# A change to a kernel

A Trainium2 kernel in raw Bass. Each change is traced through the code before it is run; then its result is given, and at the end why.

## The inputs

From the reference program:

~~~python
kernel_name = 'mk_adaln_attn_ffn_d1_seqx_r4_6fad38'
~~~

The reference program's inputs, by name, type and shape:

~~~text
x: float32 [64, 64, 512]
itok_B_0_7: int32 [64]
fside_8xS_0: float32 [8, 64]
itok_B_0_6: int32 [64]
L0_cond_weights: float32 [8, 64, 64]
L0_attn_WA: float32 [512, 256]
L0_attn_bA: float32 [256]
L0_attn_WB: float32 [256, 64]
L0_attn_bB: float32 [64]
L0_attn_WC: float32 [256, 1024]
L0_attn_bC: float32 [1024]
L0_attn_WUQ: float32 [128, 2048]
L0_attn_WUK: float32 [128, 2048]
L0_attn_WUV: float32 [128, 2048]
L0_attn_WZ: float32 [2048, 512]
L0_attn_bZ: float32 [512]
L0_cond2_W: float32 [512, 512]
L0_cond2_A: float32 [8, 16, 512]
L0_cond2_Bm: float32 [8, 512, 16]
L0_cond2_scalings: float32 [8]
L0_ffn_Wg: float32 [512, 4]
L0_ffn_bg: float32 [4]
L0_ffn_W1: float32 [4, 512, 2048]
L0_ffn_W2: float32 [4, 2048, 512]
~~~

## The kernel

This version passes the check below. Parts that the changes do not touch are left out, as marked.

~~~python
from contextlib import ExitStack
import numpy as np
import concourse.bass as bass
from concourse import mybir
F32 = mybir.dt.float32
F32R = mybir.dt.float32r
BF16 = mybir.dt.bfloat16
I32 = mybir.dt.int32
U32 = mybir.dt.uint32
ALU = mybir.AluOpType
ACT = mybir.ActivationFunctionType
AX = mybir.AxisListType.X
P = 128
B, C, T = 64, 64, 512
NSUB, NADAPT, RANK = 8, 8, 16
NH, DH, DR, L = 16, 128, 64, 128
SCALE = float(np.float32((DH + DR) ** -0.5))
MASKED = -1.0e30
TC = T // P
GB = 8
NG = B // GB
GT = GB * C
NPAIR = GT // P
NU = NH // 2
NTOK = B * C
NT = NTOK // P
NE, HID = 4, 2048
CAP = NTOK // NE
NCH = CAP // P
HC = HID // P
BITS = 3
TRIALS = 30 // BITS
# ... lines 33 to 39 stand in the diff
    def rope(feature, size):
        theta = np.exp(-(feature // 2).astype(np.float32) / np.float32(size)
                       * np.log(np.float32(10000.0))).astype(np.float32)
        angle = (np.arange(1, C + 1, dtype=np.float32)[None] * theta[:, None]).astype(np.float32)
        sign = np.where(feature % 2 == 0, -1.0, 1.0).astype(np.float32)[:, None]
        return np.cos(angle), np.sin(angle) * sign
    p = np.arange(P)
    pairs = [rope(u * P + p, DR * NH) for u in range(NU)]
    cosk, sink = rope(p % DR, DR)
# ... lines 49 to 57 stand in the diff
        "trial": np.broadcast_to(trial.view(np.float32), (P, CANDS * TRIALS)),
    }
def const_table(name):
    columns = const_columns()
    return np.concatenate([columns[n] for n in TABLES[name]], 1).astype(np.float32)
def split_product(nc, out, pairs, start=True, stop=True):
    last = None
    for n, ((ah, al), (bh, bl)) in enumerate(pairs):
        nc.tensor.matmul(out, ah, bh, start=start and n == 0, stop=False)
        nc.tensor.matmul(out, ah, bl, start=False, stop=False)
        last = nc.tensor.matmul(out, al, bh, start=False, stop=stop and n == len(pairs) - 1)
    return last
def spread_weights(nc, K, dve, g, batches):
    for j in batches:
        h, n = j % 2, j // 2
        rows = slice(h * C, (h + 1) * C)
        s = dve.value_load(K["subj"][0:1, bass.ds(g * GB + j, 1)], min_val=0, max_val=NSUB - 1)
        nc.vector.tensor_copy(K["wblk"][rows, n, rows], K["wsub"][rows, bass.ds(s, 1), :].squeeze(1)
                              ).then_inc(K.sems["wblk_ready"], 1)
def absorb_weights(nc, K, A, W):
    HG = NH // 4
    with ExitStack() as ctx:
        def sb(name, shape, dt=F32):
            return ctx.enter_context(nc.sbuf_tensor(name, shape, dt))
        def bank(name):
            return ctx.enter_context(nc.psum_tensor(name, [P, 512], F32))
        def sem(name):
            return ctx.enter_context(nc.semaphore(name))
# ... lines 86 to 89 left out
        wc = sb("wc_raw", [P, 2, DR * NH])
        wb = sb("wb_raw", [P, 2, DR])
        upT = {n: sb(f"upT_{n}", [P, 2, 512]) for n in "qkv"}
        bank_t = {n: bank(f"w_t{n}") for n in "qkv"}
        bank_a = bank("w_a")
        bank_m = [bank(f"w_m{i}") for i in range(4)]
# ... lines 96 to 107 left out
        block = ctx.enter_context(nc.Block())
        wz_d = A["WZ"].rearrange("(h d) n -> d h n", d=DH)
        @block.sync
        def _(sp):
            sp.dma_start(K["always"][:, :], A["always"]).then_inc(consts_in, 16)
            def up_chunk(i):
                cols = slice(i * 4 * DH, (i + 1) * 4 * DH)
# ... lines 115 to 133 left out
        def _(act):
            with nc.allow_non_contiguous_dma(reason="a few small vectors, once"):
                act.dma_start(K["subj"][:, :], A["subj"].partition_broadcast(NSUB)).then_inc(small_in, 16)
                for h in range(2):
                    act.dma_start(K["bB"][h * DR:(h + 1) * DR, :],
                                  A["bB"].rearrange("(p o) -> p o", o=1)).then_inc(small_in, 16)
                    act.dma_start(K["wsub"][h * C:(h + 1) * C, :, :],
# ... lines 141 to 146 left out
                act.dma_start(K["attend"][:, :], A["attend"]).then_inc(small_in, 16)
# ... lines 148 to 168 left out
            nc.scalar.copy(W["WBh"][:, :, :, :],
                           wb[:, :, :].unsqueeze(2).to_broadcast([P, 2, 2, DR])).then_inc(s_hi, 1)
        @block.gpsimd
        def _(pool):
# ... lines 173 to 180 left out
            nc.gpsimd.tensor_tensor(W["WBl"][:, :, :, :],
                                    wb[:, :, :].unsqueeze(2).to_broadcast([P, 2, 2, DR]),
                                    W["WBh"][:, :, :, :].bitcast(F32), ALU.subtract).then_inc(s_lo, 1)
        @block.vector
        def _(dve):
# ... lines 186 to 191 left out
            for i in range(HG):
# ... lines 193 to 203 left out
                if i == 1:
                    dve.wait_ge(small_in, SMALL)
                    nc.vector.tensor_scalar(K["sel"][:, :], K["subj"][:, :], K.parts["part"][0:NSUB, :], None,
                                            ALU.is_equal).then_inc(zeroed, 1)
                    dve.wait_ge(zeroed, 2)
                if i in (1, 2):
                    spread_weights(nc, K, dve, 0, range((i - 1) * GB // 2, i * GB // 2))
            dve.wait_ge(sum_mm, 1)
            nc.vector.tensor_copy(K["colsum"][:, :], bank_t["k"][:, 0:4].rearrange("p (i two) -> p i two", two=2)[:, :, 0])
        @block.tensor
        def _(pe):
            def transposes(i):
                for n in "qkv":
# ... lines 217 to 221 left out
                    for j in range(4):
                        h = 4 * i + j
                        last = nc.tensor.transpose(bank_t[n][:, j * P:(j + 1) * P], up[n][:, h * P:(h + 1) * P],
                                                   K.parts["ident"])
# ... lines 226 to 228 left out
            for i in range(HG):
# ... lines 230 to 236 left out
                for j in range(4):
                    cols = slice(j * P, (j + 1) * P)
# ... lines 239 to 250 left out
            for i in range(2):
                for c in range(TC):
                    last = nc.tensor.matmul(bank_t["k"][:, 2 * i:2 * i + 2], wa[:, c, i * L:(i + 1) * L],
                                            K.parts["ones"][:, 0:2], start=c == 0, stop=c == TC - 1)
            last.then_inc(sum_mm, 1)
def lora_tiles(K):
    return (K["wblk"][:, :, :].rearrange("p n d -> p (n d)"),
            K["wsub"][:, :, :].rearrange("p n d -> p (n d)").rearrange("p (c n r) -> p c n r", c=TC, n=NADAPT))
HB = NH // 2
UB = NU // 2
STEPS = 2 * NPAIR
def attention(nc, K, A, W, out):
    with ExitStack() as ctx:
        def sb(name, shape, dt=F32):
            return ctx.enter_context(nc.sbuf_tensor(name, shape, dt))
        def bank(name):
            return ctx.enter_context(nc.psum_tensor(name, [P, 512], F32))
        def sem(name):
# ... lines 269 to 275 stand in the diff
        cond_h = nc.alloc_sbuf_tensor_at("cond_h", [P, TC, GT], F32R, offset=region)
        cond_l = nc.alloc_sbuf_tensor_at("cond_l", [P, TC, GT], F32R, offset=region + half_region)
        kv32, q32 = sb("kv32", [P, GT + C]), sb("q32", [P, GT])
        lat32 = (kv32[:, 0:GT], q32[:, :])
        lat_h, lat_l = sb("lat_h", [P, 2, GT], F32R), sb("lat_l", [P, 2, GT], F32R)
        kv_tok = sb("kv_tok", [P, GB, L])
        q_rope = sb("q_rope", [P, UB, GT])
        raw, swapped = sb("rope_raw", [P, GT]), sb("rope_swapped", [P, GT])
        lat_bias = (raw, swapped)
        bias_sel = swapped[0:NSUB, :].rearrange("n (b d) -> n b d", b=GB)
        score = sb("score", [P, HB, C])
        prob = sb("prob", [P, 2, HB, C])
        rmax, rsum, rinv = sb("rmax", [P, HB]), sb("rsum", [P, HB]), sb("rinv", [P, HB])
        wait_here = sb("wait_here", [1, 1])
        probT = sb("probT", [P, UB, P])
# ... lines 291 to 297 stand in the diff
            kvt_mm kvt_ev keys_mm qr_mm raw_ev swap_ev cos_ev sin_ev rope_done ka_mm ka_ev s_mm score_ev max_ev sub_ev
            exp_ev sum_ev inv_ev prob_ev pt_mm pt_ev mix0_mm mix1_mm mix0_hi mix1_hi mix0_lo mix1_lo wz_mm x2_ev""".split()
        S = {n: sem("at_" + n) for n in names}
        S.update((n, K.sems[n]) for n in ("x_in", "wblk_ready"))
        xres_in = K.xres_in
        x2_out = K.x2_out
        block = ctx.enter_context(nc.Block())
        x_d = A["x"].rearrange("(g n j) c t -> g (j c) n t", n=NPAIR, j=2)
        out_d = out.rearrange("(g n j) c t -> g (j c) n t", n=NPAIR, j=2)
        NR = NU + 1
        def over_groups(eng, first, body):
            first()
# ... lines 310 to 313 left out
        def _(sp):
            def first():
                pass
            def body(g, more):
# ... lines 318 to 330 left out
                for t in range(NPAIR):
                    sp.wait_ge(S["x2_ev"], g * STEPS + NPAIR + t + 1)
# ... lines 333 to 335 left out
                        sp.dma_start(x_res[:, t - 1, :], x_d[g + 1, :, t - 1, :]).then_inc(xres_in[t - 1], 16)
                if more:
                    sp.wait_ge(x2_out[1], g * 32 + 32)
                    sp.dma_start(x_res[:, NPAIR - 1, :], x_d[g + 1, :, NPAIR - 1, :]).then_inc(xres_in[NPAIR - 1], 16)
            over_groups(sp, first, body)
        @block.gpsimd
        def _(pool):
            def bias_rows(g):
                pool.wait_ge(S["rope_done"], g * NR)
                nc.gpsimd.tensor_tensor(bias_sel[:, :, :],
                                        K["sel"][:, bass.ds(g * GB, GB)].unsqueeze(2).to_broadcast([NSUB, GB, C]),
                                        K["fside"][:, :].unsqueeze(1).to_broadcast([NSUB, GB, C]),
# ... lines 348 to 357 stand in the diff
                nc.gpsimd.tensor_tensor(q_rope[:, u % UB, :].rearrange("p (b t) -> p b t", b=GB),
                                        raw[:, :].rearrange("p (b t) -> p b t", b=GB),
                                        cos.unsqueeze(1).to_broadcast([P, GB, C]), ALU.mult).then_inc(S["cos_ev"], 1)
            def gated(g, i):
                pool.wait_ge(S["inv_ev"], g * STEPS + i + 1)
                nc.gpsimd.tensor_tensor(prob[:, i % 2, :, :], prob[:, i % 2, :, :],
                                        rinv[:, :].unsqueeze(2).to_broadcast([P, HB, C]),
                                        ALU.mult).then_inc(S["prob_ev"], 1)
            def residual_bias(g, t):
                pool.wait_ge(xres_in[t], g * 16 + 16)
                nc.gpsimd.tensor_tensor(x_res[:, t, :], x_res[:, t, :], K["bZ"][:, :],
                                        ALU.add).then_inc(S["xres_biased"], 1)
            def project_front(g):
                keys_cos(g)
                for u in range(UB):
                    q_cos(g, u)
            def first():
# ... lines 375 to 399 left out
            over_groups(pool, first, body)
        @block.scalar
        def _(act):
            def latent_bias(g):
                act.wait_ge(S["bias_mm"], g + 1)
                for i in range(2):
                    nc.scalar.activation(lat_bias[i][:, :], bank_p[0][:, :], ACT.Identity, bias=K["bA"][:, i:i + 1],
                                         scale=K["colsum"][:, i:i + 1]).then_inc(S["lb_ev"], 1)
# ... lines 408 to 417 left out
            def keys_raw(g):
                act.wait_ge(S["lat_ev"], g * 2 + 2)
                act.wait_ge(S["keys_mm"], g + 1)
                nc.scalar.activation(raw[:, :], bank_p[1][:, :], ACT.Identity, bias=K["bB"][:, 0:1]
                                     ).then_inc(S["raw_ev"], 1)
            def q_raw(g, u):
                act.wait_ge(S["qr_mm"], g * NU + u + 1)
                act.wait_ge(S["swap_ev"], g * NR + u + 1)
                act.wait_ge(S["cos_ev"], g * NR + u + 1)
                nc.scalar.activation(raw[:, :], bank_p[u % 2][:, :], ACT.Identity, bias=K["bC"][:, u:u + 1]
                                     ).then_inc(S["raw_ev"], 1)
            def keys_absorbed(g, h):
                act.wait_ge(S["ka_mm"], g * NH + h + 1)
# ... lines 431 to 437 stand in the diff
                               ).then_inc(S["pt_ev"], 1)
            def mix_hi(g, i):
                for h in range(2):
                    act.wait_ge(S[("mix0_mm", "mix1_mm")[h]], g * STEPS + i + 1)
                    nc.scalar.copy(mix_h[:, i % 2, h, :, :], bank_m[h][:, :].rearrange("p (u q) -> p u q", u=UB)
                                   ).then_inc(S[("mix0_hi", "mix1_hi")[h]], 1)
            def first():
                latent_bias(0)
                for c in range(TC):
                    cond_hi(0, c)
                latent_hi(0, 0)
                latent_hi(0, 1)
                keys_raw(0)
                for u in range(UB):
                    q_raw(0, u)
                for h in range(HB):
# ... lines 454 to 458 left out
            def body(g, more):
# ... lines 460 to 465 left out
                for u in range(UB, NU):
# ... lines 467 to 495 left out
                if more:
                    keys_raw(g + 1)
                    for u in range(UB):
                        q_raw(g + 1, u)
                    for h in range(HB):
# ... lines 501 to 509 left out
            over_groups(act, first, body)
        @block.vector
        def _(dve):
# ... lines 513 to 516 left out
            def latent(g, i):
                dve.wait_ge(S["lb_ev"], g * 2 + 2)
                dve.wait_ge(S["lat_mm"], g * 2 + i + 1)
                nc.vector.tensor_tensor(lat32[i], bank_p[1 - i][:, :], lat_bias[i][:, :],
                                        ALU.add).then_inc(S["lat_ev"], 1)
            def wrap_keys(g):
                nc.vector.tensor_tensor(kv32[:, GT:GT + C], bank_p[1][:, 0:C], lat_bias[0][:, 0:C],
                                        ALU.add).then_inc(S["wrap_ev"], 1)
# ... lines 525 to 528 left out
            def turn(r, sin):
                dve.wait_ge(S["raw_ev"], r + 1)
                dve.wait_ge(S["rope_done"], r)
                nc.vector.memset(wait_here[:, :], 0.0)
                nc.vector.stream_shuffle(swapped[:, :], raw[:, :], [i ^ 1 for i in range(32)]
                                         ).then_inc(S["swap_ev"], 1)
                dve.wait_ge(S["swap_ev"], r + 1)
                v = swapped[:, :].rearrange("p (b t) -> p b t", b=GB)
                nc.vector.tensor_tensor(v, v, sin.unsqueeze(1).to_broadcast([P, GB, C]), ALU.mult
                                        ).then_inc(S["sin_ev"], 1)
                dve.wait_ge(S["sin_ev"], r + 1)
            def keys_rope(g):
                r = g * NR
# ... lines 542 to 552 stand in the diff
                dve.wait_ge(S["cos_ev"], r + 1)
                nc.vector.tensor_tensor(q_rope[:, u % UB, :], q_rope[:, u % UB, :], swapped[:, :], ALU.add
                                        ).then_inc(S["rope_done"], 1)
            def mix_lo(g, i):
                for h in range(2):
                    dve.wait_ge(S[("mix0_hi", "mix1_hi")[h]], g * STEPS + i + 1)
                    nc.vector.tensor_tensor(mix_l[:, i % 2, h, :, :], bank_m[h][:, :].rearrange("p (u q) -> p u q", u=UB),
                                            mix_h[:, i % 2, h, :, :].bitcast(F32), ALU.subtract
                                            ).then_inc(S[("mix0_lo", "mix1_lo")[h]], 1)
            def per_head(row):
                return row[:, :].unsqueeze(2).to_broadcast([P, HB, C])
            def less_max(g, i, first=False):
                n = g * STEPS + i + 1
# ... lines 566 to 574 stand in the diff
                dve.wait_ge(S["max_ev"], n)
                nc.vector.tensor_tensor(score[:, :, :], score[:, :, :], per_head(rmax),
                                        ALU.subtract).then_inc(S["sub_ev"], 1)
            def softmax_sum(g, i, first=False):
                n = g * STEPS + i + 1
                dve.wait_ge(S["exp_ev"], n)
                nc.vector.tensor_reduce(rsum[:, :], prob[:, i % 2, :, :], AX, ALU.add).then_inc(S["sum_ev"], 1)
                dve.wait_ge(S["sum_ev"], n)
                if not first:
                    dve.wait_ge(S["prob_ev"], n - 1)
                nc.vector.reciprocal(rinv[:, :], rsum[:, :]).then_inc(S["inv_ev"], 1)
            def x2_tile(g, i):
# ... lines 587 to 589 left out
                dve.wait_ge(S["wz_mm"], g * STEPS + i + 1)
                nc.vector.tensor_tensor(x_res[:, t, :], bank_o[:, :], x_res[:, t, :],
                                        ALU.add).then_inc(S["x2_ev"], 1)
# ... lines 593 to 596 left out
            def first():
# ... lines 598 to 605 left out
                for u in range(UB):
                    queries_rope(0, u)
                less_max(0, 0, first=True)
                softmax_sum(0, 0, first=True)
# ... lines 610 to 673 left out
            over_groups(dve, first, body)
        @block.tensor
        def _(pe):
            def bias_rows(g, first=False):
                pe.wait_ge(S["bias_sel_ready"], g + 1)
                if not first:
                    pe.wait_ge(S["ka_ev"], g * NH - 1)
                nc.tensor.matmul(bank_p[0][:, :], K.parts["ones"][0:NSUB, :], bias_sel[:, :, :].rearrange("n b d -> n (b d)"),
                                 start=True, stop=True).then_inc(S["bias_mm"], 1)
            def cond(g, c, first=False):
                if c == 0:
                    pe.wait_ge(S["x_in"], g * 16 + 16)
                    pe.wait_ge(S["wblk_ready"], g * GB + GB)
                    if not first:
# ... lines 688 to 703 left out
            def kv_tokens(g):
                pe.wait_ge(S["wrap_ev"], g + 1)
                for k in range(2):
                    pe.wait_ge(S["ka_ev"], g * NH + HB - 1 + k)
                    for n in range(4):
                        b = 4 * k + n
                        last = nc.tensor.transpose(bank_p[k][:, n * P:(n + 1) * P], kv32[:, b * C:b * C + P],
                                                   K.parts["ident"])
# ... lines 712 to 719 left out
            def q_rope_mm(g, u):
                if u == UB:
                    pe.wait_ge(S["kvt_ev"], g * 2 + 1)
                elif u == UB + 1:
# ... lines 724 to 726 left out
                cols = slice(u * P, (u + 1) * P)
# ... lines 728 to 730 left out
            def keys_absorbed(g, h):
                if h % HB < 2:
                    pe.wait_ge(S["raw_ev"], g * NR + h // HB * UB + 4 + h % HB)
                else:
                    pe.wait_ge(S["ka_ev"], g * NH + h - 1)
                cols = slice(h * P, (h + 1) * P)
                split_product(nc, bank_p[h % 2][:, :], [((W["Ah"][:, cols], W["Al"][:, cols]),
                                                         (lat_h[:, 0, :], lat_l[:, 0, :]))]
                              ).then_inc(S["ka_mm"], 1)
            def scores(g, i, first=False):
                hb, n = i // NPAIR, i % NPAIR
                if n == 0:
# ... lines 743 to 759 stand in the diff
                pe.wait_ge(S["pt_ev"], g * STEPS + i)
                for u in range(UB):
                    last = nc.tensor.transpose(bank_t[:, u * P:(u + 1) * P],
                                               prob[:, i % 2, 2 * u:2 * u + 2, :].rearrange("p h k -> p (h k)"),
                                               K.parts["ident"])
                last.then_inc(S["pt_mm"], 1)
            def mix(g, i):
                n = i % NPAIR
                if i == 0:
                    pe.wait_ge(S["kvt_ev"], g * 2 + 2)
                pe.wait_ge(S["pt_ev"], g * STEPS + i + 1)
                pe.wait_ge(S["mix0_lo"], g * STEPS + i)
                pe.wait_ge(S["mix1_lo"], g * STEPS + i)
                last = {}
                for j in range(2):
                    for h in range(2):
                        rows = slice(h * C, (h + 1) * C)
                        toks = slice(j * C, (j + 1) * C)
                        last[h] = nc.tensor.matmul(bank_m[h][:, :].rearrange("p (u q) -> p u q", u=UB)[:, :, toks],
                                                   kv_tok[rows, (2 * n + j - h) % GB, :], probT[rows, :, toks],
# ... lines 780 to 782 left out
            def wz(g, i, heads):
                hb = i // NPAIR
                for k in heads:
                    h, u = k // UB, k % UB
                    if k == 0:
                        pe.wait_ge(S["mix0_lo"], g * STEPS + i + 1)
                        pe.wait_ge(S["x2_ev"], g * STEPS + i)
                    if k == UB:
                        pe.wait_ge(S["mix1_lo"], g * STEPS + i + 1)
                    head = HB * hb + 2 * u + h
                    last = split_product(nc, bank_o[:, :], [((mix_h[:, i % 2, h, u, :], mix_l[:, i % 2, h, u, :]),
                                                             (W["Mh"][:, head, :], W["Ml"][:, head, :]))],
                                         start=k == 0, stop=k == HB - 1)
                    if k == HB - 1:
                        last.then_inc(S["wz_mm"], 1)
            def first():
                bias_rows(0, first=True)
                for c in range(TC):
                    cond(0, c, first=True)
                latent(0, 0)
                latent(0, 1)
                rope_keys(0)
                for u in range(UB):
                    q_rope_mm(0, u)
                for h in range(HB):
                    keys_absorbed(0, h)
                scores(0, 0, first=True)
                scores(0, 1, first=True)
                kv_tokens(0)
            def body(g, more):
                prob_transpose(g, 0)
                scores(g, 2)
                mix(g, 0)
                prob_transpose(g, 1)
                scores(g, 3)
                mix(g, 1)
                for u in range(UB):
                    q_rope_mm(g, UB + u)
                    wz(g, 0, (2 * u, 2 * u + 1))
                prob_transpose(g, 2)
                keys_absorbed(g, 8)
                keys_absorbed(g, 9)
# ... lines 825 to 829 left out
                scores(g, 4)
                prob_transpose(g, 3)
                wz(g, 2, range(HB))
                mix(g, 3)
                scores(g, 5)
                wz(g, 3, range(HB))
                prob_transpose(g, 4)
                scores(g, 6)
# ... lines 838 to 841 left out
                scores(g, 7)
                mix(g, 5)
                if more:
# ... lines 845 to 859 left out
                    for u in range(UB):
# ... lines 861 to 871 left out
                    scores(g + 1, 0)
                    wz(g, 6, (6, 7))
                    mix(g, 7)
                    scores(g + 1, 1)
                    kv_tokens(g + 1)
                    wz(g, 7, range(HB))
                else:
                    wz(g, 4, range(HB))
# ... lines 880 to 882 left out
                    wz(g, 5, range(4, HB))
# ... lines 884 to 886 left out
                    wz(g, 6, range(4, HB))
                    wz(g, 7, range(HB))
            over_groups(pe, first, body)
# ... lines 890 to 896 left out
CH = BT // P
PAIR = 2
def pair0_tiles(K):
    tile = K["pair0"][:, :, :].rearrange("p c n -> p (c n)")
    half = TC * PAIR * P
    return (tile[:, 0:half].rearrange("p (c k n) -> p c k n", c=TC, k=PAIR),
            tile[:, half:].rearrange("p (k n) -> p k n", k=PAIR))
# ... lines 904 to 906 left out
def load_pair0(nc, K, sp, A, e):
    (w1, w2), (w1_d, w2_d) = pair0_tiles(K), expert_weights(A)
    with nc.allow_non_contiguous_dma(reason="rows of 1 KiB"):
        sp.dma_start(w1.rearrange("p c k n -> p c (k n)"), w1_d[e, 0]).then_inc(K.sems["pair0_in"], 16)
    sp.dma_start(w2, w2_d[e, 0]).then_inc(K.sems["pair0_in"], 16)
def routing(nc, K, A, x2, flat, R):
    with ExitStack() as ctx:
        def sb(name, shape, dt=F32):
            return ctx.enter_context(nc.sbuf_tensor(name, shape, dt))
        def bank(name):
            return ctx.enter_context(nc.psum_tensor(name, [P, 512], F32))
        def sem(name):
            return ctx.enter_context(nc.semaphore(name))
        NR = NADAPT * RANK
        EJ = NE * NT
        load_table(nc, ctx, K, "route")
        c = K.parts
# ... lines 924 to 936 left out
        logitT = sb("logitT", [2 * NE, GT])
        x_in_sb = (K["x_res"], K["rows"])
        HALF = TC * GT * 4
        half_at = {("h", 1): K["xh_at"] + HALF, ("l", 1): K["xl_at"] + HALF, ("h", 2): nc.sbuf_base}
        late_h = sb("xTh", [P, SLOTS - 2, TC, GT], F32R)
        half_at["h", 3] = half_at["h", 2] + HALF
        half_at["l", 2] = nc.sbuf_base
        late_l = sb("xTl", [P, SLOTS - 2, TC, GT], F32R)
        xTh = [K["xh"][:, k, :, :] for k in range(2)] + [late_h[:, k, :, :] for k in range(SLOTS - 2)]
        xTl = [K["xl"][:, k, :, :] for k in range(2)] + [late_l[:, k, :, :] for k in range(SLOTS - 2)]
        low32 = sb("low32", [NR, GT])
        lowh, lowl = sb("lowh", [NR, SLOTS, GT], F32R), sb("lowl", [NR, SLOTS, GT], F32R)
        flat_sb = sb("flat_sb", [P, 4, T])
        logit = sb("logit", [P, NT, NE])
        bank_t = [bank(f"r_t{i}") for i in range(TC)]
        bank_x, bank_l, bank_f = bank("r_x"), bank("r_l"), [bank("r_f0"), bank("r_f1")]
# ... lines 953 to 962 left out
        above = K["rows"][:, :, :].rearrange("p n t -> p (n t)")[:, 0:NE * CANDS * NT].rearrange(
# ... lines 964 to 982 left out
        lo_halves = [nc.alloc_sbuf_tensor_at(f"is_lo{slot}{half}", [P, 2, LQ, P], BF16, offset=half_at[half, slot])
                     for slot in (1, 2) for half in ("h", "l")]
# ... lines 985 to 995 left out
        S = {n: sem("rt_" + n) for n in names}
# ... lines 997 to 1001 left out
        block = ctx.enter_context(nc.Block())
# ... lines 1003 to 1021 left out
        def _(pool):
            pool.wait_ge(S["fl_mm"], row_free)
            pool.wait_ge(S["hi_ready"], 1)
            for e in range(NE):
                mine = slice(e * NT, (e + 1) * NT)
                nc.gpsimd.tensor_tensor(row[e][:, :, :, :], is_hi[:, mine, :].unsqueeze(2).to_broadcast([P, NT, NV, NCH]),
                                        value[:, mine, :].unsqueeze(3).to_broadcast([P, NT, NV, NCH]),
                                        ALU.mult).then_inc(S["row_ready"], 1)
# ... lines 1030 to 1032 left out
            for k in range(CH):
                pool.indirect_dma_start(K["rows"][:, k, :], None, flat,
# ... lines 1035 to 1078 left out
        def _(dve):
# ... lines 1080 to 1091 left out
            def front(g):
# ... lines 1093 to 1095 left out
                if g == 0:
# ... lines 1097 to 1099 left out
                    link(v.tensor_scalar(lora_sel[:, :], lora_sel[:, :], scal[:, :], None, ALU.mult))
                dve.wait_ge(S["low_mm"], g + 1)
                v.tensor_tensor(low32[:, :].rearrange("p (b t) -> p b t", b=GB),
                                bank_x[:, :].rearrange("p (b t) -> p b t", b=GB),
                                lora_sel[:, group_of(g) * GB:(group_of(g) + 1) * GB].unsqueeze(2).to_broadcast([NR, GB, C]),
                                ALU.mult).then_inc(S["low_ev"], 1)
# ... lines 1106 to 1108 left out
            def logits_out(g):
                dve.wait_ge(S["lg_mm"], g + 1)
                v.tensor_tensor(logit[:, group_of(g) * NPAIR:(group_of(g) + 1) * NPAIR, :],
                                bank_l[:, 0:NPAIR * NE].rearrange("p (t e) -> p t e", e=NE),
                                bg[:, :].unsqueeze(1).to_broadcast([P, NPAIR, NE]), ALU.add).then_inc(S["lg_ev"], 1)
# ... lines 1114 to 1123 left out
            for k in range(NE):
                one = logit[:, :, k:k + 1]
                if k + 1 < NE:
                    v.tensor_tensor(cmpk[:, k, :, k + 1:NE], one.to_broadcast([P, NT, NE - 1 - k]),
                                    logit[:, :, k + 1:NE], ALU.is_ge)
                if k:
                    v.tensor_tensor(cmpk[:, k, :, 0:k], one.to_broadcast([P, NT, k]), logit[:, :, 0:k], ALU.is_gt)
            link(v.tensor_reduce(lmax[:, :], logit[:, :, :], AX, ALU.max))
            link(v.tensor_reduce(rank[:, :, :], cmpk[:, :, :, :].rearrange("p k j e -> p j e k"), AX, ALU.add))
            link(v.tensor_scalar(top[:, :, :], rank[:, :, :], 1.5, None, ALU.is_lt))
            link(v.tensor_tensor(ex[:, :, :], logit[:, :, :], lmax[:, :].unsqueeze(2).to_broadcast([P, NT, NE]),
                                 ALU.subtract))
            link(v.tensor_scalar(ex[:, :, :], ex[:, :, :], -87.0, None, ALU.max))
            link(v.tensor_scalar(ey[:, :, :], ex[:, :, :], float(np.float32(np.log2(np.e))), 12582912.0,
                                 ALU.mult, ALU.add))
            link(v.tensor_scalar(ek[:, :, :], ey[:, :, :], 12582912.0, None, ALU.subtract))
            link(v.scalar_tensor_tensor(out=ex[:, :, :], in0=ek[:, :, :], scalar=-0.693359375, in1=ex[:, :, :],
                                        op0=ALU.mult, op1=ALU.add))
            link(v.scalar_tensor_tensor(out=ex[:, :, :], in0=ek[:, :, :], scalar=2.12194440e-4, in1=ex[:, :, :],
                                        op0=ALU.mult, op1=ALU.add))
            coefficients = [1.0 / n for n in (5040.0, 720.0, 120.0, 24.0, 6.0, 2.0, 1.0)]
            link(v.tensor_scalar(ep[:, :, :], ex[:, :, :], coefficients[0], None, ALU.mult))
            for k in coefficients[1:]:
                link(v.scalar_tensor_tensor(out=ep[:, :, :], in0=ep[:, :, :], scalar=k, in1=ex[:, :, :],
                                            op0=ALU.add, op1=ALU.mult))
            link(v.tensor_scalar(ei[:, :, :], ek[:, :, :], 127.0, 8388608.0, ALU.add, ALU.mult))
            link(v.scalar_tensor_tensor(out=e2[:, :, :], in0=ep[:, :, :], scalar=1.0,
                                        in1=ei[:, :, :].bitcast(F32), op0=ALU.add, op1=ALU.mult))
            link(v.tensor_tensor(e2[:, :, :], e2[:, :, :], top[:, :, :], ALU.mult))
            link(v.tensor_reduce(esum[:, :], e2[:, :, :], AX, ALU.add))
            link(v.reciprocal(einv[:, :], esum[:, :]))
            link(v.tensor_tensor(gate[:, :, :].rearrange("p e j -> p j e"), e2[:, :, :],
                                 einv[:, :].unsqueeze(2).to_broadcast([P, NT, NE]), ALU.mult))
            link(v.scalar_tensor_tensor(out=key[:, :, :].rearrange("p e j -> p j e"), in0=top[:, :, :], scalar=-1.0,
                                        in1=gate[:, :, :].rearrange("p e j -> p j e"), op0=ALU.add, op1=ALU.add))
            counts = [0]
            val = value[:, :, :].rearrange("p (e j) v -> p e j v", e=NE)
            meanwhile = [
                lambda: v.tensor_copy(ones_b[:, :], c["ones"]),
                lambda: v.tensor_copy(before_b[:, :], c["before"]),
# ... lines 1164 to 1169 left out
                lambda: v.tensor_copy(val[:, :, :, 0], c["tile"].unsqueeze(1).to_broadcast([P, NE, NT])),
                lambda: v.tensor_copy(val[:, :, :, 1], c["part"].unsqueeze(2).to_broadcast([P, NE, NT])),
# ... lines 1172 to 1175 left out
            def total(mask, width):
                link(v.tensor_reduce(count[:, :, 0:width], mask, AX, ALU.add))
# ... lines 1178 to 1186 left out
            link(v.tensor_scalar(positive[:, :].unsqueeze(2), totals[:, :, 0:1], float(CAP), None, ALU.is_ge))
            link(v.memset(thr[:, :], 0))
            for i in range(TRIALS):
                trial = c["trial"][:, CANDS * i:CANDS * (i + 1)].bitcast(I32)
                link(v.tensor_tensor(cand[:, :, :], thr[:, :].unsqueeze(2).to_broadcast([P, NE, CANDS]),
                                     trial.unsqueeze(1).to_broadcast([P, NE, CANDS]), ALU.bitwise_or))
                link(v.tensor_tensor(above[:, :, :, :], key[:, :, :].unsqueeze(2).to_broadcast([P, NE, CANDS, NT]),
                                     cand[:, :, :].bitcast(F32).unsqueeze(3).to_broadcast([P, NE, CANDS, NT]),
                                     ALU.is_ge))
                total(above[:, :, :, :], CANDS)
                link(v.tensor_scalar(hit[:, :, :], totals, float(CAP), float(1 << (BITS * (TRIALS - 1 - i))),
                                     ALU.is_ge, ALU.mult))
                with nc.allow_low_precision(reason="at most seven equal powers of two: exact"):
                    link(v.tensor_reduce(step_bits[:, :], hit[:, :, :], AX, ALU.add))
                link(v.tensor_tensor(thr[:, :], thr[:, :], step_bits[:, :], ALU.bitwise_or))
            link(v.tensor_tensor(thrf[:, :], thr[:, :].bitcast(F32), positive[:, :], ALU.mult))
            link(v.scalar_tensor_tensor(out=thrf[:, :], in0=positive[:, :], scalar=-1.0, in1=thrf[:, :],
                                        op0=ALU.add, op1=ALU.add))
            limit = thrf[:, :].unsqueeze(2).to_broadcast([P, NE, NT])
            link(v.tensor_tensor(over[:, :, :], key[:, :, :], limit, ALU.is_gt))
            link(v.tensor_tensor(same[:, :, :], key[:, :, :], limit, ALU.is_equal))
            total(over[:, :, :].unsqueeze(2), 1)
            link(v.tensor_scalar(need[:, :].unsqueeze(2), totals[:, :, 0:1], -1.0, float(CAP), ALU.mult, ALU.add))
# ... lines 1210 to 1212 left out
            link(v.tensor_tensor(chosen[:, :, :], earlier, need[:, :].unsqueeze(2).to_broadcast([P, NE, NT]),
                                 ALU.is_lt))
            link(v.tensor_tensor(chosen[:, :, :], chosen[:, :, :], same[:, :, :], ALU.mult))
            link(v.tensor_tensor(chosen[:, :, :], chosen[:, :, :], over[:, :, :], ALU.add))
            v.tensor_copy(mark[:, :, :], chosen[:, :, :]).then_inc(S["prefix_ready"], 1)
            dve.wait_ge(S["prefix_mm"], 2)
            link(v.scalar_tensor_tensor(out=rest[:, 0, :, :], in0=earlier, scalar=1.0, in1=chosen[:, :, :],
                                        op0=ALU.add, op1=ALU.mult))
# ... lines 1221 to 1225 left out
            v.tensor_tensor(is_hi[:, :, :],
                            slot_hi[:, :, :].rearrange("p e j -> p (e j)").unsqueeze(2).to_broadcast([P, EJ, NCH]),
                            c["iota"][:, 0:NCH].unsqueeze(1).to_broadcast([P, EJ, NCH]),
                            ALU.is_equal).then_inc(S["hi_ready"], 1)
            def lo_tiles(q):
                e, j = q * LQ // NT, q * LQ % NT
                v.tensor_tensor(is_lo(q), iota_b[:, :].unsqueeze(1).to_broadcast([P, LQ, P]),
                                slot_lo[:, e, j:j + LQ].unsqueeze(2).to_broadcast([P, LQ, P]),
# ... lines 1234 to 1237 left out
            for e in range(NE):
                dve.wait_ge(S["list_mm"], (e + 1) * NT)
                link(v.tensor_copy(listed[:, :, :], LIST_BANK[e][:, 0:NV * NCH].rearrange("p (v c) -> p v c", v=NV)))
                v.scalar_tensor_tensor(out=R["token"][:, e * NCH:(e + 1) * NCH], in0=listed[:, 0, :], scalar=float(P),
                                       in1=listed[:, 1, :], op0=ALU.mult, op1=ALU.add)
                link(v.tensor_tensor(tokf[:, :], listed[:, 2, :], listed[:, 3, :], ALU.add))
                v.tensor_tensor(R["gate"][:, e * NCH:(e + 1) * NCH], tokf[:, :], listed[:, 4, :], ALU.add).then_inc(S["list_ev"], 1)
# ... lines 1245 to 1248 left out
        def _(pe):
# ... lines 1250 to 1293 left out
            def operands(g, t):
                s, cols = slot_of(g), slice(t * P, (t + 1) * P)
                return [(xTh[s][:, i, cols], xTl[s][:, i, cols]) for i in range(TC)] + [(lowh[:, s, cols],
                                                                                         lowl[:, s, cols])]
            def logitsT(g):
# ... lines 1299 to 1303 left out
                parts = [(xTh[s][:, i, :], xTl[s][:, i, :]) for i in range(TC)] + [(lowh[:, s, :], lowl[:, s, :])]
                for i, part in enumerate(parts):
# ... lines 1306 to 1342 left out
            def prefix():
# ... lines 1344 to 1348 left out
                for j in range(NT - 1):
                    last = nc.tensor.matmul(out[:, :, j + 1:NT], ones_b[:, :],
                                            mark[:, :, j:j + 1].to_broadcast([P, NE, NT - 1 - j]),
# ... lines 1352 to 1373 left out
            for k in range(CH):
                pe.wait_ge(first_in[k], 16)
                for i in range(TC):
                    last = nc.tensor.transpose(bank_t[i][:, k * P:(k + 1) * P], K["rows"][:, k, i * P:(i + 1) * P], ident)
                    if k == CH - 1:
                        last.then_inc(S["xt_mm"], 1)
def experts(nc, K, A, out, flat, R):
    with ExitStack() as ctx:
        def sb(name, shape, dt=F32):
            return ctx.enter_context(nc.sbuf_tensor(name, shape, dt))
        def bank(name):
            return ctx.enter_context(nc.psum_tensor(name, [P, 512], F32))
        def sem(name):
            return ctx.enter_context(nc.semaphore(name))
# ... lines 1388 to 1391 left out
        rows = K["rows"]
# ... lines 1393 to 1406 left out
        bank_x = [bank("e_x0"), bank("e_x1")]
        bank_h = [bank("e_h0"), bank("e_h1")]
        bank_y = [bank(f"e_y{i}") for i in range(CH)]
        names = """w1_hi w1_lo w2_hi w2_lo index_in index_out xt_mm xt_hi xt_lo h_mm h_act h_hi h_lo
            y_mm y_ev scattered here""".split()
        S = {n: sem("ex_" + n) for n in names}
# ... lines 1413 to 1415 left out
        block = ctx.enter_context(nc.Block())
# ... lines 1417 to 1420 left out
        def over_batches(eng, first, body):
            first()
# ... lines 1423 to 1441 left out
        def _(sp):
            def load(e, m):
# ... lines 1444 to 1446 left out
                with nc.allow_non_contiguous_dma(reason="rows of 1 KiB"):
# ... lines 1448 to 1458 left out
        def _(pool):
# ... lines 1460 to 1472 left out
            def take_waits(b, k):
                pool.wait_ge(waited[k], b + 1)
                nc.gpsimd.tensor_tensor(wait_here[:, 1 + k:2 + k], wait_here[:, 0:1], wait_here[:, 0:1],
                                        ALU.add).then_inc(waited[k], 1)
            def gather(b):
                pool.wait_ge(S["index_in"], b)
                take_waits(b, 0)
                for c in range(CH):
                    pool.indirect_dma_start(rows[:, c, :], None, flat,
                                            bass.IndirectOffsetOnAxis(ap=tok_in[:, c:c + 1], axis=0)
                                            ).then_inc(S["rows_in"], 16)
            def scatter(b, chunks):
# ... lines 1485 to 1488 left out
                for c in chunks:
                    pool.indirect_dma_start(out_rows, bass.IndirectOffsetOnAxis(ap=tok_out[:, c:c + 1], axis=0),
                                            y_sb[:, c, :], None, compute_op=ALU.add).then_inc(S["scattered"], 16)
            def first():
# ... lines 1493 to 1513 left out
            over_batches(pool, first, body)
        @block.scalar
        def _(act):
# ... lines 1517 to 1544 left out
            def first():
# ... lines 1546 to 1564 left out
            over_batches(act, first, body)
        @block.vector
        def _(dve):
# ... lines 1568 to 1581 left out
            def gated(b):
                dve.wait_ge(S["y_mm"], b * HC + HC + Y0)
                for c in (1, 3):
                    nc.vector.tensor_scalar(y_sb[:, c, :], bank_y[c][:, :], R["gate"][:, bass.ds(b * CH + c, 1)],
                                            None, ALU.mult).then_inc(S["y_ev"], 1)
            def first():
# ... lines 1588 to 1607 left out
            over_batches(dve, first, body)
        @block.tensor
        def _(pe):
# ... lines 1611 to 1615 left out
            def spend(n, k, start=False, stop=False):
                pe.wait_ge(S["h_lo"], n + 1)
                pe.wait_ge(S["w2_lo"], n + 1)
                for c in range(CH):
                    cols = slice(c * P, (c + 1) * P)
# ... lines 1621 to 1623 left out
            def x_transposes(b, i):
                pe.wait_ge(S["rows_in"], b * CH * 16)
                for c in range(CH):
                    last = nc.tensor.transpose(bank_x[i % 2][:, c * P:(c + 1) * P], rows[:, c, i * P:(i + 1) * P],
                                               K.parts["ident"])
# ... lines 1629 to 1631 left out
            def first():
# ... lines 1633 to 1664 left out
            over_batches(pe, first, body)
class Kept(dict):
    pass
def load_table(nc, ctx, K, name):
    K[name] = ctx.enter_context(nc.sbuf_tensor(f"table_{name}", [P, sum(TABLES[name].values())], F32))
    at = 0
    for part, width in TABLES[name].items():
        K.parts[part] = K[name][:, at:at + width]
        at += width
def block_program(nc, A, out):
    with ExitStack() as ctx:
        K = Kept()
        K.parts = {}
        load_table(nc, ctx, K, "always")
        K["stage"] = ctx.enter_context(nc.sbuf_tensor("stage", [P, NPAIR, T], F32))
        K.sems = {n: ctx.enter_context(nc.semaphore(n)) for n in ("x_in", "wblk_ready", "w_in", "pair0_in", "rows_in")}
        K.xres_in = [ctx.enter_context(nc.semaphore(f"xres_in{t}")) for t in range(NPAIR)]
        K.x2_out = [ctx.enter_context(nc.semaphore(f"x2_out{k}")) for k in range(2)]
        for name, shape in (("x_res", [P, NPAIR, T]), ("wsub", [P, NSUB, C]), ("wblk", [P, NPAIR, P]), ("wg", [P, TC, NE])):
            K[name] = ctx.enter_context(nc.sbuf_tensor(name, shape, F32))
        with ExitStack() as early:
            def eb(name, shape, dt=F32):
                return early.enter_context(nc.sbuf_tensor(name, shape, dt))
            load_table(nc, early, K, "attend")
# ... lines 1689 to 1695 stand in the diff
                     Ah=eb("Ah", [P, NH * L], F32R), Al=eb("Al", [P, NH * L], F32R),
                     Mh=eb("Mh", [P, NH, T], F32R), Ml=eb("Ml", [P, NH, T], F32R))
            absorb_weights(nc, K, A, W)
            attention(nc, K, A, W, out)
        flat = nc.dram_tensor("flat_dram", (NTOK, T), F32, kind="Internal").ap()
        R = dict(token=ctx.enter_context(nc.sbuf_tensor("slot_token", [P, NE * NCH], I32)),
                 gate=ctx.enter_context(nc.sbuf_tensor("slot_gate", [P, NE * NCH], F32)))
        K["rows"] = ctx.enter_context(nc.sbuf_tensor("rows", [P, CH, T], F32))
        for name in ("xh", "xl"):
            K[name + "_at"] = nc.sbuf_base
            K[name] = ctx.enter_context(nc.sbuf_tensor(name, [P, 2, TC, BT], F32R))
# ... lines 1707 to 1714 left out
def kernel(**inputs):
# ... lines 1716 to 1718 left out
    arrays = {f"in_{short}_dram": np.ascontiguousarray(inputs[name]) for short, name in _INS.items()}
# ... lines 1720 to 1722 left out
    out = nc.dram_tensor("out_0_dram", (B, C, T), F32, kind="ExternalOutput").ap()
# ... lines 1724 to 1726 left out
~~~

## The check

Each version is built for the chip and then run in the instruction-level simulator with its race detector on. The run must end, and the outputs must be finite and agree with the reference within bounds. A version can fail by a data race, a semaphore race, a deadlock, NaN or inf, wrong values, a read of memory that it has not written, or a refusal by the build. The simulator fills memory that was never written with NaN and refuses most reads of bytes that still belong to an earlier tile.

## Change 1, to the kernel above

~~~diff
--- before.py
+++ after.py
@@ -33,7 +33,7 @@
 CANDS = 2 ** BITS - 1
 TABLES = {
     "always": {"ident": P, "ones": P, "part": 1},
-    "attend": {"mask": C, "cosq": NU * C, "sinq": NU * C, "cosk": 2 * C, "sink": C},
+    "attend": {"mask": NU // 2 * C, "cosq": NU * C, "sinq": NU * C, "cosk": C, "sink": C},
     "route": {"before": P, "iota": P, "adapter": 1, "tile": NT, "fold": NE, "trial": CANDS * TRIALS},
 }
 def const_columns():
@@ -49,9 +49,9 @@
     trial = np.array([c << (BITS * (TRIALS - 1 - i)) for i in range(TRIALS) for c in range(1, CANDS + 1)], np.int32)
     return {
         "ident": np.eye(P), "ones": np.ones((P, P)), "part": p[:, None],
-        "mask": np.where(np.arange(C)[None] <= (p % C)[:, None], 0.0, MASKED),
+        "mask": np.tile(np.where(np.arange(C)[None] <= (p % C)[:, None], 0.0, MASKED), (1, NU // 2)),
         "cosq": np.concatenate([c for c, _ in pairs], 1), "sinq": np.concatenate([s for _, s in pairs], 1),
-        "cosk": np.concatenate([cosk * (p[:, None] // DR == h) for h in range(2)], 1), "sink": sink,
+        "cosk": cosk, "sink": sink,
         "before": p[:, None] < p[None], "iota": np.broadcast_to(p[None], (P, P)), "adapter": p[:, None] // RANK,
         "tile": np.broadcast_to(np.arange(NT)[None], (P, NT)),
         "fold": p[:, None] % NE == np.arange(NE)[None],
@@ -269,7 +269,7 @@
             return ctx.enter_context(nc.semaphore(name))
         x_cond = K["stage"]
         x_res = K["x_res"]
-        kblk = K["kblk"]
+        k_rope = K["k_rope"]
         region = nc.sbuf_base
         kabs = sb("k_absorbed", [P, HB, GT])
         half_region = TC * GT * 4
@@ -291,7 +291,7 @@
         mix_h = sb("mix_h", [P, 2, 2, UB, P], F32R)
         mix_l = sb("mix_l", [P, 2, 2, UB, P], F32R)
         bank_p = [bank("bank_p0"), bank("bank_p1")]
-        bank_s = [bank("bank_s0"), bank("bank_s1")]
+        bank_s = ctx.enter_context(nc.psum_tensor("bank_s", [P, 2, 512], F32))
         bank_t, bank_o = bank("bank_t"), bank("bank_o")
         bank_m = [bank("bank_m0"), bank("bank_m1")]
         names = """xres_biased wrap_ev bias_sel_ready bias_mm lb_ev cond_mm cond_hi cond_lo lat_mm lat_ev lat_hi lat_lo
@@ -348,10 +348,10 @@
                                         ALU.mult).then_inc(S["bias_sel_ready"], 1)
             def keys_cos(g):
                 pool.wait_ge(S["raw_ev"], g * NR + 1)
-                nc.gpsimd.tensor_tensor(kblk[:, :, :, :],
-                                        raw[:, :].rearrange("p (b t) -> p b t", b=GB).unsqueeze(2).to_broadcast([P, GB, 2, C]),
-                                        K.parts["cosk"].rearrange("p (h t) -> p h t", h=2).unsqueeze(1).to_broadcast(
-                                            [P, GB, 2, C]), ALU.mult).then_inc(S["cos_ev"], 1)
+                nc.gpsimd.tensor_tensor(k_rope[:, :].rearrange("p (b t) -> p b t", b=GB),
+                                        raw[:, :].rearrange("p (b t) -> p b t", b=GB),
+                                        K.parts["cosk"].unsqueeze(1).to_broadcast([P, GB, C]),
+                                        ALU.mult).then_inc(S["cos_ev"], 1)
             def q_cos(g, u):
                 pool.wait_ge(S["raw_ev"], g * NR + u + 2)
                 cos = K.parts["cosq"][:, u * C:(u + 1) * C]
@@ -431,7 +431,8 @@
                 nc.scalar.copy(kabs[:, h % HB, :], bank_p[h % 2][:, :]).then_inc(S["ka_ev"], 1)
             def exps(g, i):
                 act.wait_ge(S["sub_ev"], g * STEPS + i + 1)
-                nc.scalar.activation(prob[:, i % 2, :, :], score[:, :, :], ACT.Exp).then_inc(S["exp_ev"], 1)
+                nc.scalar.activation(prob[:, i % 2, :, :].rearrange("p (u h) t -> p h u t", h=2),
+                                     score[:, :, :].rearrange("p (h u) t -> p h u t", h=2), ACT.Exp).then_inc(S["exp_ev"], 1)
             def prob_transposed(g, i):
                 act.wait_ge(S["pt_mm"], g * STEPS + i + 1)
                 nc.scalar.copy(probT[:, :, :], bank_t[:, :].rearrange("p (u q) -> p u q", u=UB)
@@ -542,11 +543,8 @@
                 dve.wait_ge(S["lat_ev"], g * 2 + 2)
                 turn(r, K.parts["sink"])
                 dve.wait_ge(S["cos_ev"], r + 1)
-                for h in range(2):
-                    rows = slice(h * DR, (h + 1) * DR)
-                    last = nc.vector.tensor_tensor(kblk[rows, :, h, :], kblk[rows, :, h, :],
-                                                   swapped[rows, :].rearrange("p (b t) -> p b t", b=GB), ALU.add)
-                last.then_inc(S["rope_done"], 1)
+                nc.vector.tensor_tensor(k_rope[:, :], k_rope[:, :], swapped[:, :], ALU.add
+                                        ).then_inc(S["rope_done"], 1)
             def queries_rope(g, u):
                 r = g * NR + 1 + u
                 turn(r, K.parts["sinq"][:, u * C:(u + 1) * C])
@@ -566,9 +564,9 @@
                 dve.wait_ge(S["s_mm"], n)
                 if not first:
                     dve.wait_ge(S["exp_ev"], n - 1)
-                nc.vector.scalar_tensor_tensor(out=score[:, :, :],
-                                               in0=bank_s[i % 2][:, :].rearrange("p (h t) -> p h t", h=HB), scalar=SCALE,
-                                               in1=K.parts["mask"].unsqueeze(1).to_broadcast([P, HB, C]),
+                nc.vector.scalar_tensor_tensor(out=score[:, :, :].rearrange("p (h u) t -> p h (u t)", h=2),
+                                               in0=bank_s[:, :, 0:UB * C], scalar=SCALE,
+                                               in1=K.parts["mask"].unsqueeze(1).to_broadcast([P, 2, UB * C]),
                                                op0=ALU.mult, op1=ALU.add).then_inc(S["score_ev"], 1)
                 dve.wait_ge(S["score_ev"], n)
                 nc.vector.tensor_reduce(rmax[:, :], score[:, :, :], AX, ALU.max).then_inc(S["max_ev"], 1)
@@ -743,17 +741,20 @@
                     pe.wait_ge(S["ka_ev"], g * NH + HB * (hb + 1))
                     pe.wait_ge(S["rope_done"], g * NR + 1 + UB * (hb + 1))
                 if not first:
-                    pe.wait_ge(S["score_ev"], g * STEPS + i - 1)
+                    pe.wait_ge(S["score_ev"], g * STEPS + i)
                 half = [slice(j * C, (j + 1) * C) for j in range(2)]
                 tok = [slice((2 * n + j) * C, (2 * n + j + 1) * C) for j in range(2)]
-                for j in range(2):
-                    nc.tensor.matmul(bank_s[i % 2][half[j], :], q32[:, tok[j]], kabs[:, :, tok[j]],
-                                     start=True, stop=False)
+                for h in range(2):
+                    for j in range(2):
+                        nc.tensor.matmul(bank_s[half[j], h, 0:UB * C].rearrange("p (u t) -> p u t", u=UB), q32[:, tok[j]],
+                                         kabs[:, :, tok[j]].rearrange("p (u h) t -> p h u t", h=2)[:, h, :, :],
+                                         start=True, stop=False)
                 for u in range(UB):
-                    for j in range(2):
-                        last = nc.tensor.matmul(bank_s[i % 2][half[j], u * P:(u + 1) * P], q_rope[:, u, tok[j]],
-                                                kblk[:, 2 * n + j, :, :].rearrange("p h t -> p (h t)"),
-                                                start=False, stop=u == UB - 1)
+                    for h in range(2):
+                        rows = slice(h * DR, (h + 1) * DR)
+                        for j in range(2):
+                            last = nc.tensor.matmul(bank_s[half[j], h, u * C:(u + 1) * C], q_rope[rows, u, tok[j]],
+                                                    k_rope[rows, tok[j]], start=False, stop=u == UB - 1)
                 last.then_inc(S["s_mm"], 1)
             def prob_transpose(g, i):
                 pe.wait_ge(S["prob_ev"], g * STEPS + i + 1)
@@ -1689,7 +1690,7 @@
             K.update(bA=eb("bA", [P, 2]), bC=eb("bC", [P, NU]), bB=eb("bB", [P, 1]), bZ=eb("bZ", [P, T]),
                      fside=eb("fside", [NSUB, C]), subj=eb("subj", [NSUB, B], I32),
                      sel=eb("sel", [NSUB, B]),
-                     colsum=eb("colsum", [P, 2]), kblk=eb("k_blocks", [P, GB, 2, C]))
+                     colsum=eb("colsum", [P, 2]), k_rope=eb("k_rope", [P, GT]))
             W = dict(WAh=eb("WAh", [P, TC, 2 * L], F32R), WAl=eb("WAl", [P, TC, 2 * L], F32R),
                      WCh=eb("WCh", [P, 2, DR * NH], F32R), WCl=eb("WCl", [P, 2, DR * NH], F32R),
                      WBh=eb("WBh", [P, 2, 2, DR], F32R), WBl=eb("WBl", [P, 2, 2, DR], F32R),
~~~

### Trace

**Step 1. The diff, hunk by hunk.**
- `TABLES["attend"]`: `mask` goes from C to `NU // 2 * C` = 256 columns, and `cosk` from 128 to 64.
- `const_columns`: the mask is tiled four times; `cosk` loses its block factor.
- `attention` head: the name `kblk` becomes `k_rope`.
- PSUM: two tensors `bank_s0` and `bank_s1` become one `bank_s` of [P, 2, 512].
- `keys_cos` (Pool): writes `k_rope` [P, 512] instead of `kblk` [P, 8, 2, 64].
- `exps` (ACT): score is read as (h u), prob is written as (u h).
- `keys_rope` (DVE): one in-place add instead of two half adds; `rope_done` still rises by one.
- `less_max` (DVE): reads both banks, columns 0:256 of each, against the wider mask.
- `scores` (PE): the wait changes from `i - 1` to `i`; four start matmuls, then 16 rope matmuls over 64 rows each.
- `block_program`: `k_rope` [P, GT] replaces `k_blocks`.

**Step 2. Tables and space.** Mask grows by 192 columns and `cosk` shrinks by 64, so the table gains 128 floats = 512 B per partition. `k_blocks` was 8·2·64·4 = 4096 B and `k_rope` is 512·4 = 2048 B. The net is 1536 B less. In PSUM, `bank_p` takes 2 banks, `bank_s` 2, `bank_t` and `bank_o` 2, `bank_m` 2. That makes 8, which is the whole memory, as before.

**Step 3. Does `k_rope` hold what the block form held?** The old `cosk` was zeroed outside half h; the duplicated halves come from `wb[...].unsqueeze(2).to_broadcast([P, 2, 2, DR])` and from `bB` being loaded for both h. So `raw` carries the same key in partitions 0–63 and 64–127. `keys_cos` writes all of `k_rope` before `cos_ev`. The DVE add waits on `cos_ev >= r + 1`, while `turn` itself waits for `sin_ev` before returning. The product and the add both cover 128 partitions and 512 columns. Values agree with the old non-zero blocks.

**Step 4. Could Pool overwrite `k_rope` for g+1 while scores(g, 7) still reads it?** `keys_cos(g + 1)` waits on `raw_ev`, raised by `keys_raw(g + 1)` after `keys_mm`. The matmuls behind `keys_mm` for g+1 are in left-out lines, but the printed PE order places the next group's work under `if more:` after `scores(g, 7)`. The Trainium skill's TensorE page says matmuls start and complete in program order, so `keys_mm` would follow those reads. No suspicion remains on the visible order.

**Step 5. Score matmuls, operands and flags.** With UB = 4, the start matmul for (h, j) has a stationary of 128 × 64 and a moving operand of 4 × 64 = 256 columns. It writes partitions 64j..64j+63 of bank h. Its heads are 2u+h. The rope matmul takes `q_rope[rows, u, ...]`, rows 64h..64h+63, which is head 2u+h because pair u spans features of two 64-wide heads. Both of its inputs start at partition 64h, and it writes column u·64 of the same bank.

Do the four `start=True` matmuls clear each other's bits? Per the PSUM page of the Trainium skill, a start clears one bank over the quadrants written. The four (h, j) cases are distinct in bank or in quadrants, and each sets bits for columns 0–255 before the accumulations. Row tile 0 writes only bank 0 and row tile 64 only bank 1, so the two row tiles do not meet in a bank.

**Step 6. Softmax order.** `less_max` writes `score` index h·4+u from bank h, column u·64+t. The mask holds four copies of the 64-column pattern, giving [P, 2, 256] on every operand. Only one input is PSUM. `rmax` and the subtraction stay in that order. `exps` reads (h, u) and writes prob index 2u+h, with three free dimensions. `rsum`, `rinv` and `prob_transpose` use prob order throughout. The permutation closes correctly.

**Step 7. Reuse of `bank_s`.** Formerly step i used `bank_s[i % 2]`, so two consecutive steps had separate banks. Now every step writes both banks, and step number N = 8g + i must follow the DVE read of step N−1. `score_ev` rises once per step, so the required value is 8g + i. The new line is `pe.wait_ge(S["score_ev"], g * STEPS + i)`. A middle trip, g = 0, i = 2, waits for 2: steps 0 and 1 have been read. g = 1, i = 0 waits for 8: correct.

Is the wait taken on the first trips? It stands under `if not first:`. PE `first()` still has `scores(0, 0, first=True)` and then `scores(0, 1, first=True)`. The first call needs no wait. The second also skips it, though it needs `score_ev >= 1`.

**Step 8. Does another line order scores(0, 1) after the DVE read of step 0?** Inside `scores`, the `ka_ev` and `rope_done` waits sit under `if n == 0:`. For i = 1, n = 1 % 4 = 1, so they are skipped. Between the two calls PE has no other instruction. Scores(0, 0) raises `s_mm` to 1, and PE goes straight to the start matmul on `bank_s[0:64, 0, 0:256]`. DVE waits `s_mm >= 1` and reads `bank_s[:, :, 0:256]`. Nothing orders that read before the PE writes: same bytes, banks and quadrants. PE would also collide with DVE in the bank, or replace step 0's scores outright.

**Step 9. Remaining places.** For later groups, `scores(g + 1, 1)` now waits for `less_max(g + 1, 0)` before `wz(g, 7, ...)` is issued. Whether DVE puts `x2_tile(g, 7)` ahead of that, which would lock, is in left-out lines. It would come only at the end of group 0, long after step 8.

**Step 10. Weighing.** The arithmetic, flags and head order hold. The single-buffered score banks are guarded from step 2 on, but the second call in `first()` bypasses the guard. The write of scores(0, 1) against `less_max(0, 0)` is unordered on every schedule. A data race on `bank_s` is forecast, ahead of any wrong values it would cause or any later hang.

Verdict before the run: it fails with a data race (chance of passing: 4 in 100).

### Result

The version failed with a data race.

~~~text
PsumBankConflict: PSUM bank conflict (core 0): DVE READ(bank_s) and the earlier PE WRITE(bank_s) both use PSUM bank 2, partitions 0-31, and nothing orders them: the earlier instruction is PE instruction #204 and engine DVE is only synchronized with PE instructions through #203.
Prior Instruction I-2081 :  PE Matmult out=[dt.float32@bank_s_set:[[1024, 64], [1, 256]]] in=[dt.float32@k_absorbed_set+128:[[4096, 128], [1024, 4], [1, 64]], dt.float32@q32_set+128:[[512, 128], [1, 64]]] start_tensor_calc=True stop_tensor_calc=False tile_size=(128, 64) tile_position=(0, 0) 
Current Instruction I-1250 : DVE TensorScalarPtr wait:S[at_s_mm]>=1 out=[dt.float32@score_set:[[512, 128], [1, 512]]] in=[dt.float32@bank_s_set:[[1024, 128], [512, 2], [1, 256]], 0.07216878235340118, dt.float32@table_attend_set:[[1408, 128], [0, 2], [1, 256]]] op0=AluOpType.mult reverse0=False op1=AluOpType.add reverse1=False apply_transpose=False is_tensor_scalar_addr=False is_scalar_tensor_tensor=True is_tensor_tensor_scan=False negate_second_output=False  update:S[at_score_ev]++1
~~~

## Trying a fix

Steps 7 and 8 found this. PE #204, reading `k_absorbed_set+128` and `q32_set+128`, is the opening matmul of `scores(0, 1, first=True)`; the DVE read in `less_max(0, 0)`, with `S[at_s_mm]>=1`, covers PE only through #203. That call must wait for `score_ev` 1; only `scores(0, 0)` may skip it.

~~~diff
--- before.py
+++ after.py
@@ -809,5 +809,5 @@
                     keys_absorbed(0, h)
                 scores(0, 0, first=True)
-                scores(0, 1, first=True)
+                scores(0, 1)
                 kv_tokens(0)
             def body(g, more):
~~~

Without `first=True` the call waits for `score_ev >= 1`, so PE writes `bank_s` only after the DVE read of step 0. `less_max(0, 0)` needs only `s_mm` 1, already raised, so no cycle shows there. No count or space changes. The remaining risk is a deadlock in the left-out DVE body, where the stricter wait may meet `mix_lo` or `x2_tile` placed before `less_max`; the lookahead in `first()` makes a safe order likely. Chance of passing: 70 in 100.

The patched version passed the check.

The run confirms the cure in the simulator; the patched version was not run on a chip. The wait adds no more order than the merged `bank_s` needs: it holds `scores(0, 1)` behind only the first instruction of `less_max(0, 0)`, the one that reads `bank_s` and raises `score_ev`, and not behind the maximum and the subtraction after it. The forecast's "likely" about a safe order guessed at left-out DVE lines; the check ended without a deadlock. No other printed call skips the wait wrongly.

## Why change 1 failed

Before the change `bank_s[i % 2]` gave step 1 the other bank, so a first call without a wait was safe.

The rule that decides comes from the Trainium skill's PSUM page: a PE write and a VectorE read of one bank and quadrant at the same time raise `PSUM_COLLISION`, and the read mostly returns wrong data. A run on a chip could go wrong too, by collision or by overwritten scores (not run).

The trace in hindsight. Step 8 decided it, on top of step 7.

Step 5 is false in "Row tile 0 writes only bank 0": the h = 1 start matmul contracts 128 rows from partition 0 and writes bank 1; the words hold only for the 64-row rope matmuls. That does not touch the fault.

Steps 4 and 9 rested on left-out lines. The patch leaves the order doubted in step 9 unchanged, and the patched version passed, so no lock arises there in the simulator. That pass also shows no failure from the head order, flags or `k_rope` reuse of steps 3 to 6.

To carry over. When a double buffer is merged into one and its wait is tightened by a step, check every call that skips the wait: a `first` flag that was safe for two initial trips is then safe for only one.
